# Keeping the x_dbl split and the softplus Relu in PSUM, with the PE job order and bank rotation rearranged to hold those banks longer

A Trainium2 kernel in raw Bass, reviewed for correctness before it was run.

## The reference

~~~python
import numpy as np
import jax
import jax.numpy as jnp
def _softmax(x, axis=-1):
    return jax.nn.softmax(x, axis=axis)
def _gelu(x):
    return jax.nn.gelu(x, approximate=True)
def _silu(x):
    return jax.nn.silu(x)
def _sigmoid(x):
    return jax.nn.sigmoid(x)
def _layernorm(x, axis=-1, eps=1e-05):
    m = jnp.mean(x, axis=axis, keepdims=True)
    v = jnp.var(x, axis=axis, keepdims=True)
    return (x - m) / jnp.sqrt(v + eps)
def _scatter_add(tgt, idx, src, axis=0):
    return tgt.at[idx].add(src)
def _segment_sum(src, seg, n):
    return jax.ops.segment_sum(src, seg, n)
kernel_name = 'mk_prb_d1_jaxref_r8_3d02a6'
def setup_inputs(seed: int=0):
    np.random.seed(seed)
    _w = jnp.asarray
    def _L0_attn_setup():
        import jax, jax.numpy as jnp
        import numpy as np
        D_MODEL = 128
        D_STATE = 16
        EXPAND = 2
        D_INNER = EXPAND * D_MODEL
        BATCH = 8
        SEQ = 256
        def _linear_init(key, fan_in, shape):
            bound = 1.0 / np.sqrt(fan_in)
            return jax.random.uniform(key, shape, jnp.float32, -bound, bound)
        def _silu(v):
            return v * jax.nn.sigmoid(v)
        key = jax.random.key(seed)
        ks = jax.random.split(key, 9)
        x = jax.random.normal(ks[0], (BATCH, SEQ, D_MODEL), jnp.float32)
        W_in = _linear_init(ks[1], D_MODEL, (D_MODEL, 2 * D_INNER))
        b_in = _linear_init(ks[2], D_MODEL, (2 * D_INNER,))
        W_x = _linear_init(ks[3], D_INNER, (D_INNER, 2 * D_STATE))
        b_x = _linear_init(ks[4], D_INNER, (2 * D_STATE,))
        W_dt = _linear_init(ks[5], D_INNER, (D_INNER, D_INNER))
        b_dt = _linear_init(ks[6], D_INNER, (D_INNER,))
        W_out = _linear_init(ks[7], D_INNER, (D_INNER, D_MODEL))
        b_out = _linear_init(ks[8], D_INNER, (D_MODEL,))
        A = jnp.tile(jnp.arange(1, D_STATE + 1, dtype=jnp.float32), (D_INNER, 1))
        A_log = jnp.log(A)
        D_param = jnp.ones((D_INNER,), jnp.float32)
        return dict(x=x, W_in=W_in, b_in=b_in, W_x=W_x, b_x=b_x, W_dt=W_dt, b_dt=b_dt, W_out=W_out, b_out=b_out, A_log=A_log, D_param=D_param)
    _L0_attn_in = _L0_attn_setup()
    def _L0_ffn_setup():
        import jax, jax.numpy as jnp
        import numpy as np
        BEST_K = 2
        def _expert(xf, w1, w3, w2):
            return jax.nn.silu(xf @ w1) * (xf @ w3) @ w2
        key = jax.random.key(seed)
        ks = jax.random.split(key, 9)
        E, S_sh, D, H = (8, 2, 128, 64)
        B, S = (2, 256)
        w = lambda k, shape: jax.random.normal(k, shape, dtype=jnp.float32) * 0.02
        return {'x': jax.random.normal(ks[0], (B, S, D), dtype=jnp.float32), 'router_w': w(ks[1], (D, E)), 'router_b': jnp.zeros((E,), dtype=jnp.float32), 'routed_w1': w(ks[2], (E, D, H)), 'routed_w3': w(ks[3], (E, D, H)), 'routed_w2': w(ks[4], (E, H, D)), 'shared_w1': w(ks[5], (S_sh, D, H)), 'shared_w3': w(ks[6], (S_sh, D, H)), 'shared_w2': w(ks[7], (S_sh, H, D))}
    _L0_ffn_in = _L0_ffn_setup()
    _d = {'L0_attn_x': _L0_attn_in['x'], 'L0_attn_W_in': _L0_attn_in['W_in'], 'L0_attn_b_in': _L0_attn_in['b_in'], 'L0_attn_W_x': _L0_attn_in['W_x'], 'L0_attn_b_x': _L0_attn_in['b_x'], 'L0_attn_W_dt': _L0_attn_in['W_dt'], 'L0_attn_b_dt': _L0_attn_in['b_dt'], 'L0_attn_W_out': _L0_attn_in['W_out'], 'L0_attn_b_out': _L0_attn_in['b_out'], 'L0_attn_A_log': _L0_attn_in['A_log'], 'L0_attn_D_param': _L0_attn_in['D_param'], 'L0_ffn_router_w': _L0_ffn_in['router_w'], 'L0_ffn_router_b': _L0_ffn_in['router_b'], 'L0_ffn_routed_w1': _L0_ffn_in['routed_w1'], 'L0_ffn_routed_w3': _L0_ffn_in['routed_w3'], 'L0_ffn_routed_w2': _L0_ffn_in['routed_w2'], 'L0_ffn_shared_w1': _L0_ffn_in['shared_w1'], 'L0_ffn_shared_w3': _L0_ffn_in['shared_w3'], 'L0_ffn_shared_w2': _L0_ffn_in['shared_w2']}
    _x0 = _d['L0_attn_x']
    _d['L0_attn_x'] = jax.random.normal(jax.random.fold_in(jax.random.key(seed), 1), (2, 2048, 128), dtype=_x0.dtype)
    del _x0
    return _d
def reference(L0_attn_x, L0_attn_W_in, L0_attn_b_in, L0_attn_W_x, L0_attn_b_x, L0_attn_W_dt, L0_attn_b_dt, L0_attn_W_out, L0_attn_b_out, L0_attn_A_log, L0_attn_D_param, L0_ffn_router_w, L0_ffn_router_b, L0_ffn_routed_w1, L0_ffn_routed_w3, L0_ffn_routed_w2, L0_ffn_shared_w1, L0_ffn_shared_w3, L0_ffn_shared_w2):
    def _L0_attn_ref(x, W_in, b_in, W_x, b_x, W_dt, b_dt, W_out, b_out, A_log, D_param):
        import jax, jax.numpy as jnp
        import numpy as np
        D_MODEL = 128
        D_STATE = 16
        EXPAND = 2
        D_INNER = EXPAND * D_MODEL
        BATCH = 8
        SEQ = 256
        def _linear_init(key, fan_in, shape):
            bound = 1.0 / np.sqrt(fan_in)
            return jax.random.uniform(key, shape, jnp.float32, -bound, bound)
        def _silu(v):
            return v * jax.nn.sigmoid(v)
        xz = x @ W_in + b_in
        x_proj, z = jnp.split(xz, 2, axis=-1)
        u = _silu(x_proj)
        A = -jnp.exp(A_log)
        x_dbl = u @ W_x + b_x
        Bm, Cm = jnp.split(x_dbl, 2, axis=-1)
        dt = jax.nn.softplus(u @ W_dt + b_dt)
        uT = jnp.swapaxes(u, 0, 1)
        dtT = jnp.swapaxes(dt, 0, 1)
        BT = jnp.swapaxes(Bm, 0, 1)
        CT = jnp.swapaxes(Cm, 0, 1)
        def step(h, inp):
            u_t, dt_t, B_t, C_t = inp
            dA = jnp.exp(dt_t[..., None] * A)
            h = h * dA + (dt_t * u_t)[..., None] * B_t[:, None, :]
            y_t = jnp.einsum('bds,bs->bd', h, C_t) + D_param * u_t
            return (h, y_t)
        h0 = jnp.zeros((x.shape[0], D_INNER, D_STATE), x.dtype)
        _, yT = jax.lax.scan(step, h0, (uT, dtT, BT, CT))
        y = jnp.swapaxes(yT, 0, 1)
        y = y * _silu(z)
        return y @ W_out + b_out
    def _L0_ffn_ref(x, router_w, router_b, routed_w1, routed_w3, routed_w2, shared_w1, shared_w3, shared_w2):
        import jax, jax.numpy as jnp
        import numpy as np
        BEST_K = 2
        def _expert(xf, w1, w3, w2):
            return jax.nn.silu(xf @ w1) * (xf @ w3) @ w2
        B, S, D = x.shape
        T = B * S
        xf = x.reshape(T, D)
        logits = xf @ router_w + router_b
        topk_vals, topk_idx = jax.lax.top_k(logits, BEST_K)
        sparse = jnp.full_like(logits, -jnp.inf)
        sparse = sparse.at[jnp.arange(T)[:, None], topk_idx].set(topk_vals)
        gates = jax.nn.softmax(sparse, axis=-1)
        routed = jax.vmap(_expert, in_axes=(None, 0, 0, 0))(xf, routed_w1, routed_w3, routed_w2)
        routed_out = jnp.einsum('etd,te->td', routed, gates)
        shared_out = jax.vmap(_expert, in_axes=(None, 0, 0, 0))(xf, shared_w1, shared_w3, shared_w2).sum(axis=0)
        return (routed_out + shared_out).reshape(B, S, D)
    x = L0_attn_x
    xn = _layernorm(x, axis=-1)
    x = x + _L0_attn_ref(xn, L0_attn_W_in, L0_attn_b_in, L0_attn_W_x, L0_attn_b_x, L0_attn_W_dt, L0_attn_b_dt, L0_attn_W_out, L0_attn_b_out, L0_attn_A_log, L0_attn_D_param) + _L0_ffn_ref(xn, L0_ffn_router_w, L0_ffn_router_b, L0_ffn_routed_w1, L0_ffn_routed_w3, L0_ffn_routed_w2, L0_ffn_shared_w1, L0_ffn_shared_w3, L0_ffn_shared_w2)
    return x
_drawn_inputs = setup_inputs
def setup_inputs(seed=0):
    import zlib
    import numpy as np
    out = dict(_drawn_inputs(seed))
    spreads = {'L0_attn_D_param': (1.0, 0.6), 'L0_ffn_router_b': (0.0, 0.8)}
    factors = {'L0_attn_b_in': 7.048,
     'L0_attn_W_x': 8.0,
     'L0_attn_b_x': 8.0,
     'L0_attn_W_dt': 8.0,
     'L0_attn_b_dt': 8.0,
     'L0_attn_A_log': 8.0,
     'L0_ffn_router_w': 8.0,
     'L0_ffn_routed_w1': 8.0,
     'L0_ffn_routed_w3': 8.0,
     'L0_ffn_routed_w2': 8.0,
     'L0_ffn_shared_w1': 8.0,
     'L0_ffn_shared_w3': 8.0,
     'L0_ffn_shared_w2': 8.0,
     'L0_attn_b_out': 7.206}
    for name, (base, spread) in spreads.items():
        noise = np.random.default_rng([zlib.crc32(name.encode()), seed]).standard_normal(out[name].shape)
        drawn = base * np.exp(spread * noise) if base else spread * noise
        out[name] = jnp.asarray(drawn.astype(out[name].dtype))
    for name, factor in factors.items():
        out[name] = (out[name] * factor).astype(out[name].dtype)
    return out
~~~

## The kernel before

This version passed the check below.

Parts that the change does not touch are left out, as marked.

~~~python
import concourse.bass as bass
from concourse import mybir
from contextlib import ExitStack
F32 = mybir.dt.float32
BF16 = mybir.dt.bfloat16
U32 = mybir.dt.uint32
ALU = mybir.AluOpType
ACT = mybir.ActivationFunctionType
EXP_LN_SET = "natural_log_exp_and_others"
P = 128
BATCH, SEQ, D = 2, 2048, 128
INNER, STATES = 256, 16
KD = INNER // P
EXPERTS, SHARED, H = 8, 2, 64
EPT = P // H
RT = EXPERTS // EPT
ET = (EXPERTS + SHARED) // EPT
CHUNK = 512
NT = CHUNK // P
CHUNKS = BATCH * SEQ // CHUNK
CPB = SEQ // CHUNK
PARTS = 3
BC = 2 * STATES
SPREAD = PARTS * (BC + EXPERTS)
EPS = 1e-5
BIG = 3.4028234e38
POOL_B = [1, 3, 5, 7, 10, 12, 14]
DVE_B = [s for s in range(STATES) if s not in POOL_B]
POOL_B_LAST = [5, 11]
DVE_C_LAST = [STATES - 3, STATES - 1]
C_RING, Y_RING, B_RING, BX_DVE_RING, BX_POOL_RING, H_RING = 4, 4, 2, 3, 2, 8
assert 2 * len(POOL_B) % BX_POOL_RING == 0 and 2 * len(DVE_B) % BX_DVE_RING == 0
assert 2 * len(POOL_B) % B_RING == 0
N_FIRST, N_WEIGHTS, N_SMALL = 3, 13 + PARTS, 4
ACT_STEPS, DVE_STEPS = 2 * 4, 2 * 2
SLOT = {"T0": 6, "R0": 7, "Z0": 8, "Z1": 8, "Z2": 9, "Z3": 9, "O0": 10, "X0": 11, "D0": 12, "D1": 13,
        "O1": 14, "O2": 15, "O3": 16, "A0": 17, "A1": 17, "A2": 18, "A3": 18, "A4": 18, "M0": 19, "M1": 19,
        "G0": 20, "M2": 20, "G1": 21, "G2": 21, "M3": 21, "G3": 22, "M4": 22}
JOBS = list(SLOT)
JOB_BANKS = 3
while len(JOBS) % JOB_BANKS:
    JOBS.append("--")
BANK = {job: i % JOB_BANKS for i, job in enumerate(JOBS)}
LOAD_B, SPREAD_B, BX, DECAY, SCAN, LOAD_C, TIMES_C, SUM = 0, 0, -1, -3, -4, -4, -6, -8
STATS, RSTD, NORM, FINISH_Y, TOP2, DIFF, RATIO, TOTAL, GATES, SILU_XZ = 2, 2, 4, 7, 8, 8, 9, 10, 10, 10
SAVE_BC, REST_1, PART_2, REST_2, DTU, SILU_UP = 13, 13, 14, 15, (14, 15), 19
LOAD_X, LOAD_RESIDUAL, SEND = 8, 7, 5
class Chunk:
    def __init__(self, k, turn=None):
        self.k, self.turn, self.parity = k, turn, k % 2
    def __add__(self, d):
        return Chunk(self.k + d, self.turn)
    def count(self, per, more):
        v = per * self.k + more
        return v if self.turn is None else self.turn * (2 * per) + v
    @property
    def index(self):
        return self.count(1, 0)
    def since(self, k):
        return self.turn is not None or self.k >= k
# ... lines 61 to 72 left out
    def pool_c_before(self, s):
        return len([i for i in range(s) if i not in self.dve_c])
    @property
    def first(self):
# ... lines 77 to 113 left out
def mixed_layer_program(nc, x, W_in, b_in, W_x, b_x, W_dt, b_dt, W_out, b_out, A_log, D_param,
# ... lines 115 to 119 left out
    with ctx:
        def sb(name, shape, dt=F32):
            return ctx.enter_context(nc.sbuf_tensor(name, shape, dt))
        def pb(name, shape):
            return ctx.enter_context(nc.psum_tensor(name, shape, F32))
        def sem(name):
            return ctx.enter_context(nc.semaphore(name))
# ... lines 127 to 134 left out
        bias_in = sb("bias_in", [P, 2 * KD])
        bias_x3 = sb("bias_x3", [SPREAD, 1])
        bias_dt = sb("bias_dt", [P, KD])
        bias_out = sb("bias_out", [1, D])
        ones = sb("ones", [1, P])
# ... lines 140 to 143 left out
        ident = sb("ident", [P, P])
        selector = sb("selector", [SPREAD, STATES + RT, P], BF16)
        rows = sb("rows", [SPREAD, STATES + EXPERTS])
        part_mask = sb("part_mask", [SPREAD, 2])
        iota = sb("iota", [P, EXPERTS])
        keep = sb("keep", [P, 2, CHUNKS])
# ... lines 150 to 158 left out
        rstd = sb("rstd", [P, NT])
        minus_mean = sb("minus_mean", [P, NT])
        shift = sb("shift", [P, NT])
        xn = sb("xn", [P, NT, D])
        xn_t = sb("xn_t", [P, CHUNK])
        logits = sb("logits", [P, NT, EXPERTS])
        top = sb("top", [P, NT, 8])
        top_at = sb("top_at", [P, NT, 8], U32)
        top_f = sb("top_f", [P, NT, 2])
        diff = sb("diff", [P, NT])
        ratio = sb("ratio", [P, NT])
        total = sb("total", [P, NT])
        gate = sb("gate", [P, NT, 2])
        pick = sb("pick", [P, NT, 2, EXPERTS])
        gates3 = sb("gates3", [P, NT, PARTS, EXPERTS])
        xz = sb("xz", [P, 2, 2 * KD, CHUNK])
        up = sb("up", [P, ET, CHUNK])
        hid = sb("hid", [P, 2, ET, CHUNK])
        rest = sb("rest", [SPREAD, CHUNK])
        part = sb("part", [SPREAD, CHUNK], BF16)
        parts = sb("parts", [SPREAD, 2, CHUNK], BF16)
        soft = sb("soft", [P, KD, CHUNK])
        dt = sb("dt", [P, 2, KD, CHUNK])
        dtu = sb("dtu", [P, 2, KD, CHUNK])
        yz = sb("yz", [P, KD, CHUNK])
        out_sb = sb("out_sb", [P, NT, D])
        carry = sb("carry", [P, KD, STATES])
        h_ring = sb("h_ring", [P, KD, H_RING, CHUNK])
        bx_dve = sb("bx_dve", [P, BX_DVE_RING, KD, CHUNK])
        bx_pool = sb("bx_pool", [P, BX_POOL_RING, KD, CHUNK])
        b_sb = sb("b_sb", [P, B_RING, CHUNK])
        c_sb = sb("c_sb", [P, C_RING, CHUNK])
        hc = sb("hc", [P, Y_RING, KD, CHUNK])
        y_ps = pb("y_ps", [P, KD, CHUNK])
        decay_ps = pb("decay_ps", [P, KD, CHUNK])
        b_ps = pb("b_ps", [P, CHUNK])
        job_ps = [pb(f"job_ps{i}", [P, CHUNK]) for i in range(JOB_BANKS)]
        last_ps = job_ps + [b_ps]
        assert len(last_ps) == NT
        s_ident = sem("identity_loaded")
        s_first = sem("first_loads")
# ... lines 200 to 214 left out
        s_xnT = sem("xn_t_ready")
        s_R = sem("logits_done")
        s_logits = sem("logits_read")
        s_diff = sem("diff_ready")
        s_top = sem("top_two_found")
        s_ratio = sem("ratio_ready")
        s_total = sem("total_ready")
        s_gate1 = sem("gate_1_ready")
        s_gate2 = sem("gate_2_ready")
        s_pick = sem("picks_weighted")
        s_gates = sem("gates_ready")
        s_Z = sem("in_proj_done")
        s_xz = sem("in_proj_read")
        s_A = sem("w1_done")
        s_up = sem("w1_read")
        s_silu = sem("silu_done")
        s_upsilu = sem("up_silu_done")
        s_X = sem("x_dbl_done")
        s_xdbl = sem("x_dbl_read")
        s_p1 = sem("part1_ready")
        s_r1 = sem("rest1_ready")
        s_p2 = sem("part2_ready")
        s_parts = sem("parts_ready")
        s_D = sem("dt_proj_done")
        s_relu = sem("dt_proj_read")
        s_soft = sem("softplus_ready")
        s_dt = sem("dt_ready")
        s_dtu = sem("dtu_ready")
        s_M = sem("w3_done")
        s_hid = sem("hid_ungated")
        s_gated = sem("hid_gated")
        s_Bps = sem("b_spread")
        s_Gps = sem("gate_spread")
        s_saved = sem("bc_saved")
        s_Bsb = [sem(f"b_loaded_{i}") for i in range(B_RING)]
        s_Csb = [sem(f"c_loaded_{i}") for i in range(C_RING)]
        s_bxd = sem("bx_by_dve")
        s_bxp = sem("bx_by_pool")
        s_decay = sem("decay_ready")
        s_scan = sem("scanned")
        s_carry = sem("carry_ready")
        s_hc = sem("hc_ready")
        s_hc_dve = sem("hc_by_dve")
# ... lines 258 to 277 left out
                    steps.leave(pairs)
            for c in chunks[last + 2:]:
                main(c)
        @block.sync
        def _(sp):
            def load_x(c):
                if c.since(2):
                    sp.wait_ge(s_xn, c.count(1, -1))
                sp.dma_start(x_t[:, c.parity], x_v[c.index]).then_inc(s_x[c.parity], 16)
            def load_residual(c):
                if c.since(1):
                    sp.wait_ge(s_sent, c.count(16, 0))
                sp.dma_start(x_res[:], x_v[c.index]).then_inc(s_res, 16)
            def send(c):
                sp.wait_ge(s_out, c.count(NT, NT))
                sp.dma_start(out_v[c.index], out_sb[:]).then_inc(s_sent, 16)
            def save_bc(n):
                sp.wait_ge(s_xdbl, n.count(1, 1))
                sp.dma_start(bc_rows[n.parity], rest[0:BC, :]).then_inc(s_saved, 16)
            def load_b(c, s):
                k = c.pool_b.index(s)
                if k == 0 and c.turn is None:
                    sp.wait_ge(s_saved, c.count(16, 16))
                if k >= B_RING or c.since(1):
                    sp.wait_ge(s_bxp, c.count(len(POOL_B), k + 1 - B_RING))
                i = ring_slot(c, len(POOL_B), k, B_RING)
                sp.dma_start(b_sb[:, i], bc_rows[c.parity, s:s + 1, :].to_broadcast([P, CHUNK])
                             ).then_inc(s_Bsb[i], 16)
            def load_c(c, s):
                if s >= C_RING or c.since(1):
                    sp.wait_ge(s_hc, c.count(STATES, s + 1 - C_RING))
                sp.dma_start(c_sb[:, s % C_RING],
                             bc_rows[c.parity, STATES + s:STATES + s + 1, :].to_broadcast([P, CHUNK])
                             ).then_inc(s_Csb[s % C_RING], 16)
            def main(c):
                n = c + 1
                for slot in range(STATES):
# ... lines 315 to 328 left out
            load_x(Chunk(0))
            sp.dma_start(ident[:], ident_c).then_inc(s_ident, 16)
            for dst, src in [
                (w_r[:], router_w), (w_in[:], W_in), (iota[:], iota_c),
            ]:
                sp.dma_start(dst, src).then_inc(s_first, 16)
            for dst, src in [
                (w1[:, 0:EXPERTS, :], routed_w1.rearrange("e d h -> d e h")),
                (w1[:, EXPERTS:, :], shared_w1.rearrange("e d h -> d e h")),
                *[(w_x3[:, :, q * BC:(q + 1) * BC], W_x.rearrange("(k p) n -> p k n", p=P)) for q in range(PARTS)],
                (rows[:], rows_c), (part_mask[:], part_mask_c),
                (w_dt[:], W_dt.rearrange("(k p) n -> p k n", p=P)),
                (w3[:, 0:EXPERTS, :], routed_w3.rearrange("e d h -> d e h")),
# ... lines 342 to 347 left out
            ]:
                sp.dma_start(dst, src).then_inc(s_weights, 16)
            load_x(Chunk(1))
            whole_run(sp, main, first=2, last=CHUNKS - 3)
            send(Chunk(CHUNKS - 1))
            sp.wait_ge(s_sent, 16 * CHUNKS)
            sp.wait_ge(s_saved, 16 * CHUNKS)
        @block.gpsimd
        def _(pool):
            def inverse_deviation(n):
                pool.wait_ge(s_stats, n.count(1, 1))
                pool.tensor_tensor(minus_mean[:], mean_var[:, :, 0], minus_one[:], ALU.mult)
                pool.tensor_tensor(var_eps[:], mean_var[:, :, 1], eps[:], ALU.add).then_inc(s_vareps, 1)
                pool.wait_ge(s_vareps, n.count(1, 1))
                pool.tensor_tensor(rstd[:], var_eps[:], minus_half[:], ALU.pow).then_inc(s_rstd, 1)
                pool.wait_ge(s_rstd, n.count(1, 1))
                pool.tensor_tensor(shift[:], minus_mean[:], rstd[:], ALU.mult).then_inc(s_shift, 1)
            def wide(ap):
                return ap.unsqueeze(3).to_broadcast([P, NT, 2, EXPERTS])
# ... lines 367 to 370 left out
            def gates(n):
                pool.wait_ge(s_gate1, n.count(1, 1))
                pool.tensor_tensor(gate[:, :, 1], ratio[:], gate[:, :, 0], ALU.mult).then_inc(s_gate2, 1)
                pool.wait_ge(s_gate2, n.count(1, 1))
                pool.tensor_tensor(pick[:], pick[:], wide(gate[:]), ALU.mult).then_inc(s_pick, 1)
                pool.wait_ge(s_pick, n.count(1, 1))
                for q in range(PARTS):
                    ins = pool.tensor_tensor(gates3[:, :, q], pick[:, :, 0], pick[:, :, 1], ALU.add)
                ins.then_inc(s_gates, 1)
            def make_selectors():
# ... lines 381 to 383 left out
                pool.tensor_copy(selector[:, STATES:].rearrange("r j (e h) -> r (j e) h", e=EPT),
                                 rows[:, STATES:].unsqueeze(2).to_broadcast([SPREAD, EXPERTS, H])).then_inc(s_selector, 1)
            def dt_times_u(n, k):
                pool.wait_ge(s_dt, n.count(KD, k + 1))
                pool.tensor_tensor(dtu[:, n.parity, k], dt[:, n.parity, k], xz[:, n.parity, k],
                                   ALU.mult).then_inc(s_dtu, 1)
            def bx(c, s):
                k = c.pool_b.index(s)
# ... lines 392 to 400 left out
                pool.tensor_tensor(bx_pool[:, ring_slot(c, len(POOL_B), k, BX_POOL_RING)], dtu[:, c.parity],
                                   b_sb[:, i].unsqueeze(1).to_broadcast([P, KD, CHUNK]),
                                   ALU.mult).then_inc(s_bxp, 1)
            def h_times_c(c, s):
                loads = STATES // C_RING
# ... lines 406 to 409 left out
                pool.tensor_tensor(hc[:, s % Y_RING], h_ring[:, :, s % H_RING],
                                   c_sb[:, s % C_RING].unsqueeze(1).to_broadcast([P, KD, CHUNK]),
                                   ALU.mult).then_inc(s_hc, 1)
            def main(c):
                for slot in range(STATES):
# ... lines 415 to 426 left out
                    if slot in DTU and n.real:
                        dt_times_u(n, DTU.index(slot))
                    d, s = at_state(c, slot, TIMES_C)
                    if d.real and s not in d.dve_c:
                        h_times_c(d, s)
            for q in range(PARTS):
                pool.dma_start(bias_x3[q * BC:(q + 1) * BC, :], b_x.rearrange("(n a) -> n a", a=1)
                               ).then_inc(s_biasx, 16)
            pool.memset(minus_half[:], -0.5).then_inc(s_half, 1)
# ... lines 436 to 440 left out
        def _(act):
            steps = Steps()
            def normalise(n):
                act.wait_ge(s_shift, n.count(1, 1))
                for t in range(NT):
                    ins = nc.scalar.activation(xn[:, t], x_t[:, n.parity, t], ACT.Identity,
                                               scale=rstd[:, t:t + 1], bias=shift[:, t:t + 1])
                ins.then_inc(s_xn, 1)
            def transposed_rows(n):
                act.wait_ge(s_T, n.count(1, 1))
                nc.scalar.copy(xn_t[:], job_ps[BANK["T0"]][:]).then_inc(s_xnT, 1)
            def decay_rates():
                act.wait_ge(s_small, 16 * N_SMALL)
                nc.scalar.activation(a_neg[:], a_log[:], ACT.Exp).then_inc(s_a, 1)
                act.wait_ge(s_a, 1)
                nc.scalar.activation(a_neg[:], a_neg[:], ACT.Copy, scale=-1.0).then_inc(s_a, 1)
            def input_projection(n, m):
                if m == 0 and n.since(2):
                    act.wait_ge(s_yz, n.count(1, -1))
                if m == 0 and n.first:
                    decay_rates()
                act.wait_ge(s_Z, n.count(2 * KD, m + 1))
                nc.scalar.activation(xz[:, n.parity, m], job_ps[BANK[f"Z{m}"]][:], ACT.Identity,
                                     bias=bias_in[:, m:m + 1]).then_inc(s_xz, 1)
            def expert_up(n, j):
                act.wait_ge(s_A, n.count(ET, j + 1))
                nc.scalar.copy(up[:, j], job_ps[BANK[f"A{j}"]][:]).then_inc(s_up, 1)
            def first_part(n):
                if n.first:
                    act.wait_ge(s_biasx, 16 * PARTS)
                    act.wait_ge(s_nobias, 1)
                act.wait_ge(s_X, n.count(1, 1))
                nc.scalar.activation(rest[:], job_ps[BANK["X0"]][0:SPREAD, :], ACT.Identity,
                                     bias=bias_x3[:, 0:1]).then_inc(s_xdbl, 1)
                act.wait_ge(s_xdbl, n.count(1, 1))
                nc.scalar.copy(part[:], rest[:]).then_inc(s_p1, 1)
            def second_part(n):
                act.wait_ge(s_r1, n.count(1, 1))
                nc.scalar.copy(part[:], rest[:]).then_inc(s_p2, 1)
            def softplus_begin(n, k):
                ps = job_ps[BANK[f"D{k}"]]
                act.wait_ge(s_D, n.count(KD, k + 1))
                nc.scalar.activation(soft[:, k], ps[:], ACT.Abs, bias=bias_dt[:, k:k + 1]).then_inc(s_act, 1)
                nc.scalar.activation(dt[:, n.parity, k], ps[:], ACT.Relu, bias=bias_dt[:, k:k + 1]).then_inc(s_relu, 1)
            def softplus_end(n, k):
                act.wait_ge(s_act, steps.next())
                nc.scalar.activation(soft[:, k], soft[:, k], ACT.Exp, scale=-1.0).then_inc(s_act, 1)
                act.wait_ge(s_act, steps.next())
                nc.scalar.activation(soft[:, k], soft[:, k], ACT.Ln, bias=1.0).then_inc(s_soft, 1)
            def silu_xz(n):
                act.wait_ge(s_xz, n.count(2 * KD, 2 * KD))
                u, z = xz[:, n.parity, 0:KD], xz[:, n.parity, KD:]
                nc.scalar.activation(u, u, ACT.Silu).then_inc(s_silu, 1)
                nc.scalar.activation(z, z, ACT.Silu).then_inc(s_silu, 1)
                nc.scalar.preload_act_table_set(EXP_LN_SET)
            def silu_up(n):
                act.wait_ge(s_up, n.count(ET, ET))
                nc.scalar.activation(up[:], up[:], ACT.Silu).then_inc(s_upsilu, 1)
                nc.scalar.preload_act_table_set(EXP_LN_SET)
            def gate_ratio(n):
                act.wait_ge(s_diff, n.count(2, 2))
                nc.scalar.activation(ratio[:], diff[:], ACT.Exp).then_inc(s_ratio, 1)
                act.wait_ge(s_ratio, n.count(1, 1))
                nc.scalar.activation(total[:], ratio[:], ACT.Identity, bias=1.0).then_inc(s_total, 1)
            def decay(c, s):
                if s == 0 and c.first:
                    act.wait_ge(s_a, 2)
                for k in range(KD):
                    if s == 0:
                        act.wait_ge(s_dt, c.count(KD, k + 1))
                    if s > 0 or c.since(1):
                        act.wait_ge(s_scan, c.count(KD * STATES, KD * (s - 1) + k + 1))
                    nc.scalar.activation(decay_ps[:, k], dt[:, c.parity, k], ACT.Exp,
                                         scale=a_neg[:, k, s:s + 1]).then_inc(s_decay, 1)
            def evacuate(n, slot):
                for job in JOBS:
                    k = int(job[1]) if job in SLOT else None
                    if SLOT.get(job) != slot - 1:
                        continue
                    if job[0] == "T":
# ... lines 521 to 556 left out
            for dst, src in small:
                act.dma_start(dst, src).then_inc(s_small, 16)
            nc.scalar.preload_act_table_set(EXP_LN_SET)
            whole_run(act, main, steps, ACT_STEPS)
        @block.vector
        def _(dve):
            V = nc.vector
# ... lines 564 to 566 left out
            def norm_stats(n):
                loaded = 16 * (n.k // 2 + 1)
                dve.wait_ge(s_x[n.parity], loaded if n.turn is None else n.turn * 16 + loaded)
                for t in range(NT):
                    ins = V.bn_stats(stats[:, t], x_t[:, n.parity, t])
                ins.then_inc(s_dve, 1)
                dve.wait_ge(s_dve, steps.next())
# ... lines 574 to 577 left out
            def route_top(n):
# ... lines 579 to 581 left out
                dve.wait_ge(s_R, n.count(1, 1))
                V.tensor_tensor(logits[:], job_ps[BANK["R0"]][:, 0:NT * EXPERTS].rearrange("p (t e) -> p t e", t=NT),
                                every_tile(bias_r[:]), ALU.add).then_inc(s_logits, 1)
                dve.wait_ge(s_logits, n.count(1, 1))
                V.memset(seat[:], 0.0)
                for t in range(NT):
                    ins = V.max(top[:, t], logits[:, t])
                ins.then_inc(s_dve, 1)
                dve.wait_ge(s_dve, steps.next())
                V.memset(seat[:], 0.0)
                for t in range(NT):
                    ins = V.max_index(top_at[:, t], top[:, t], logits[:, t])
                ins.then_inc(s_top, 1)
            def first_gate(n):
                dve.wait_ge(s_total, n.count(1, 1))
                V.tensor_tensor(pick[:], iota[:].unsqueeze(1).unsqueeze(1).to_broadcast([P, NT, 2, EXPERTS]),
                                top_f[:].unsqueeze(3).to_broadcast([P, NT, 2, EXPERTS]), ALU.is_equal)
                V.reciprocal(gate[:, :, 0], total[:]).then_inc(s_gate1, 1)
            def take_part_1(n):
                if n.first:
                    dve.wait_ge(s_weights, 16 * N_WEIGHTS)
                dve.wait_ge(s_saved, n.count(16, 16))
                dve.wait_ge(s_p1, n.count(1, 1))
                V.scalar_tensor_tensor(rest[:], part[:], part_mask[:, 0:1], rest[:], ALU.mult, ALU.add).then_inc(s_r1, 1)
            def take_part_2(n):
                dve.wait_ge(s_p2, n.count(1, 1))
                V.scalar_tensor_tensor(parts[:, n.parity], part[:], part_mask[:, 1:2], rest[:],
                                       ALU.mult, ALU.add).then_inc(s_parts, 1)
            def softplus_sum(n, k):
                dve.wait_ge(s_soft, n.count(KD, k + 1))
                V.tensor_tensor(dt[:, n.parity, k], dt[:, n.parity, k], soft[:, k], ALU.add).then_inc(s_dt, 1)
            def hidden(n, j):
                if j == 0:
                    dve.wait_ge(s_upsilu, n.count(1, 1))
                dve.wait_ge(s_M, n.count(ET, j + 1))
                V.tensor_tensor(hid[:, n.parity, j], job_ps[BANK[f"M{j}"]][:], up[:, j], ALU.mult).then_inc(s_hid, 1)
            def gated(n, j):
                dve.wait_ge(s_Gps, n.count(RT, j + 1))
                dve.wait_ge(s_hid, n.count(ET, j + 1))
                V.tensor_tensor(hid[:, n.parity, j], job_ps[BANK[f"G{j}"]][:], hid[:, n.parity, j],
                                ALU.mult).then_inc(s_gated, 1)
            def bx(c, s):
                k = c.dve_b.index(s)
                if k == 0:
                    dve.wait_ge(s_dtu, c.count(KD, KD))
                dve.wait_ge(s_Bps, c.count(len(DVE_B), k + 1))
                before = (c.dve_b if k >= BX_DVE_RING else DVE_B)[k - BX_DVE_RING]
                if k >= BX_DVE_RING:
                    dve.wait_ge(s_scan, c.count(KD * STATES, KD * (before + 1)))
                elif c.since(1):
                    dve.wait_ge(s_scan, c.count(KD * STATES, KD * (before + 1 - STATES)))
                V.tensor_tensor(bx_dve[:, ring_slot(c, len(DVE_B), k, BX_DVE_RING)], b_ps[:].unsqueeze(1).to_broadcast([P, KD, CHUNK]),
                                dtu[:, c.parity], ALU.mult).then_inc(s_bxd, 1)
            def scan(c, s):
                if s in c.pool_b:
                    k = c.pool_b.index(s)
                    bx_s = bx_pool[:, ring_slot(c, len(POOL_B), k, BX_POOL_RING)]
                    dve.wait_ge(s_bxp, c.count(len(POOL_B), k + 1))
                else:
                    k = c.dve_b.index(s)
                    bx_s = bx_dve[:, ring_slot(c, len(DVE_B), k, BX_DVE_RING)]
                    dve.wait_ge(s_bxd, c.count(len(DVE_B), k + 1))
                if s % H_RING == 0:
                    extra = 0 if c.turn is None and c.k == CHUNKS - 1 else s // H_RING
# ... lines 646 to 648 left out
                for d in range(KD):
                    dve.wait_ge(s_decay, c.count(KD * STATES, KD * s + d + 1))
                    V.tensor_tensor_scan(h_ring[:, d, s % H_RING], decay_ps[:, d], bx_s[:, d],
                                         carry[:, d, s:s + 1], ALU.mult, ALU.add).then_inc(s_scan, 1)
            def keep_carry(c, s):
                dve.wait_ge(s_scan, c.count(KD * STATES, KD * (s + 1)))
                following = (c + 1).index
                V.tensor_scalar(carry[:, :, s + 1 - H_RING:s + 1], h_ring[:, :, :, CHUNK - 1],
                                keep[:, 0, bass.ds(following, 1)], keep[:, 1, bass.ds(following, 1)],
                                ALU.max, ALU.min).then_inc(s_carry, 1)
            def h_times_c(c, s):
# ... lines 660 to 663 left out
                V.tensor_tensor(hc[:, s % Y_RING], h_ring[:, :, s % H_RING],
                                c_sb[:, s % C_RING].unsqueeze(1).to_broadcast([P, KD, CHUNK]),
                                ALU.mult).then_inc(s_hc_dve, 1)
            def finish_y(c):
                dve.wait_ge(s_sum, c.count(STATES, STATES))
                for k in range(KD):
                    V.scalar_tensor_tensor(y_ps[:, k], xz[:, c.parity, k], d_par[:, k:k + 1], y_ps[:, k],
                                           ALU.mult, ALU.add).then_inc(s_skip, 1)
                dve.wait_ge(s_skip, c.count(KD, KD))
                V.tensor_tensor(yz[:], y_ps[:], xz[:, c.parity, KD:], ALU.mult).then_inc(s_yz, 1)
            def add_residual(c, t):
                dve.wait_ge(s_O, c.count(NT, t + 1))
                if t == 0:
                    dve.wait_ge(s_res, c.count(16, 16))
                ps = last_ps[t] if c.last else job_ps[BANK[f"O{t}"]]
                V.tensor_tensor(out_sb[:, t], ps[:, 0:D], x_res[:, t], ALU.add).then_inc(s_out, 1)
            def front(n, slot):
                if slot == STATS:
# ... lines 682 to 698 left out
            def main(c):
                n = c + 1
                for slot in range(STATES):
# ... lines 702 to 718 left out
                    for t in range(NT):
                        for m, at in ((c + -1, slot), (c + -2, slot + STATES)):
                            if at == SLOT[f"O{t}"] + 1 and m.real and not m.last:
                                add_residual(m, t)
            V.memset(bias_x3[PARTS * BC:SPREAD, :], 0.0).then_inc(s_nobias, 1)
            V.memset(ones[:], 1.0)
            V.memset(carry[:], 0.0).then_inc(s_carry, 1)
# ... lines 726 to 729 left out
        def _(pe):
            mm = nc.tensor.matmul
            def bank_for(n, job):
                found = job_before(n, job)
                if found:
                    m, before = found
                    kind, j = before[0], int(before[1])
                    if kind == "T":
                        pe.wait_ge(s_xnT, m.count(1, 1))
                    elif kind == "R":
                        pe.wait_ge(s_logits, m.count(1, 1))
                    elif kind == "Z":
                        pe.wait_ge(s_xz, m.count(2 * KD, j + 1))
                    elif kind == "A":
                        pe.wait_ge(s_up, m.count(ET, j + 1))
                    elif kind == "O":
                        pe.wait_ge(s_out, m.count(NT, j + 1 - 2 * NT))
                    elif kind == "X":
                        pe.wait_ge(s_xdbl, m.count(1, 1))
                    elif kind == "D":
                        pe.wait_ge(s_relu, m.count(KD, j + 1))
                    elif kind == "M":
                        pe.wait_ge(s_hid, m.count(ET, j + 1))
                    elif kind == "G":
                        pe.wait_ge(s_gated, m.count(RT, j + 1))
                return job_ps[BANK[job]]
            def project_experts(c, t, ps):
                if t == 0:
                    pe.wait_ge(s_gated, c.count(RT, RT))
                    pe.wait_ge(s_hid, c.count(ET, ET))
                mm(ps, ones[:], bias_out[:], start=True, stop=False)
                for j in range(ET):
                    mm(ps, hid[:, c.parity, j, t * P:(t + 1) * P], w2[:, j], start=False, stop=False)
            def project_scan(c, t, ps):
                if t == 0:
                    pe.wait_ge(s_yz, c.count(1, 1))
                for k in range(KD):
                    ins = mm(ps, yz[:, k, t * P:(t + 1) * P], w_out[:, k], start=False, stop=(k == KD - 1))
                ins.then_inc(s_O, 1)
            def front_job(n, job):
                ps = bank_for(n, job)
                u = xz[:, n.parity]
                kind, j = job[0], int(job[1])
                if kind == "T" and n.first:
                    pe.wait_ge(s_ident, 16)
                if kind == "R" and n.first:
                    pe.wait_ge(s_first, 16 * N_FIRST)
                if kind == "X" and n.first:
                    pe.wait_ge(s_weights, 16 * N_WEIGHTS)
                if kind == "T":
                    pe.wait_ge(s_xn, n.count(1, 1))
                    for t in range(NT):
                        ins = nc.tensor.transpose(ps[:, t * P:(t + 1) * P], xn[:, t], ident[:])
                    ins.then_inc(s_T, 1)
                if kind == "R":
                    pe.wait_ge(s_xnT, n.count(1, 1))
                    for t in range(NT):
                        ins = mm(ps[:, t * EXPERTS:(t + 1) * EXPERTS], xn_t[:, t * P:(t + 1) * P], w_r[:],
                                 start=True, stop=True)
                    ins.then_inc(s_R, 1)
                if kind == "Z":
                    mm(ps[:], w_in[:, j * P:(j + 1) * P], xn_t[:], start=True, stop=True).then_inc(s_Z, 1)
                if kind == "A":
                    mm(ps[:], w1[:, EPT * j:EPT * (j + 1)], xn_t[:], start=True, stop=True).then_inc(s_A, 1)
                if kind == "O":
                    project_experts(n + -2, j, ps[:, 0:D])
                    project_scan(n + -2, j, ps[:, 0:D])
                if kind == "X":
                    pe.wait_ge(s_silu, n.count(2, 1))
                    pe.wait_ge(s_gates, n.count(1, 1))
                    for k in range(KD):
                        mm(ps[0:PARTS * BC, :], w_x3[:, k], u[:, k], start=(k == 0), stop=(k == KD - 1))
# ... lines 802 to 809 left out
                if kind == "M":
                    mm(ps[:], w3[:, EPT * j:EPT * (j + 1)], xn_t[:], start=True, stop=True).then_inc(s_M, 1)
                if kind == "G":
                    pe.wait_ge(s_parts, n.count(1, 1))
                    mm(ps[:], selector[:, STATES + j], parts[:, n.parity], start=True, stop=True).then_inc(s_Gps, 1)
            def spread_b(c, s):
                k = c.dve_b.index(s)
                if k == 0 and c.first:
                    pe.wait_ge(s_selector, 2)
                if k == 0:
                    pe.wait_ge(s_parts, c.count(1, 1))
                if k > 0 or c.since(1):
                    pe.wait_ge(s_bxd, c.count(len(DVE_B), k))
                mm(b_ps[:], selector[:, s], parts[:, c.parity], start=True, stop=True).then_inc(s_Bps, 1)
            def sum_states(c, s):
                if s in c.dve_c:
                    pe.wait_ge(s_hc_dve, c.dve_c.index(s) + 1)
                else:
                    pe.wait_ge(s_hc, c.count(STATES, c.pool_c_before(s) + 1))
                if s == 0 and c.since(1):
                    pe.wait_ge(s_yz, c.count(1, 0))
                for d in range(KD):
                    ins = mm(y_ps[:, d], ident[:], hc[:, s % Y_RING, d], start=(s == 0), stop=(s == STATES - 1))
# ... lines 833 to 837 left out
            def last_output(slot):
                c = Chunk(CHUNKS - 1)
                if slot == 0:
                    pe.wait_ge(s_bxd, c.count(len(DVE_B), len(c.dve_b)))
                    pe.wait_ge(s_out, c.count(NT, 0))
                for t in range(NT):
                    if slot == 0:
# ... lines 845 to 864 left out
_INS = ["L0_attn_x", "L0_attn_W_in", "L0_attn_b_in", "L0_attn_W_x", "L0_attn_b_x", "L0_attn_W_dt", "L0_attn_b_dt",
# ... lines 866 to 868 left out
def _constants(np):
# ... lines 870 to 883 left out
    iota = np.tile(np.arange(EXPERTS, dtype=np.float32), (P, 1))
    return [("ident", np.eye(P, dtype=np.float32)), ("rows", rows), ("part_mask", mask), ("iota", iota),
            ("keep", keep)]
def kernel(**inputs):
# ... lines 888 to 895 left out
    for name, a in list(data.items()) + _constants(_np):
        a = _np.ascontiguousarray(a)
        arrays[f"in_{name}_dram"] = a
        args.append(nc.dram_tensor(f"in_{name}_dram", a.shape, mybir.dt.from_np(a.dtype), kind="ExternalInput").ap())
    args.append(nc.dram_tensor("bc_rows", (2, BC, CHUNK), F32, kind="Internal").ap())
    args.append(nc.dram_tensor("out_dram", (BATCH, SEQ, D), F32, kind="ExternalOutput").ap())
# ... lines 902 to 905 left out
~~~

## The change

The change drops the SBUF copy `rest` and leaves the biased x_dbl rows in their PSUM bank while ScalarE and VectorE split them into three bf16 parts. Only the B and C rows are copied out, to `bc_sb`, for the DMA to `bc_rows`. The softplus Relu is also done in place in its PSUM bank, and VectorE adds it to the log term from there. Because the X0, D0 and D1 banks are now held longer, the jobs are re-slotted (A0 and A2 move up, O1 and O2 move back) and empty entries are put into `JOBS`, so that the next user of each bank comes after its release.

~~~diff
--- before.py
+++ after.py
@@ -32,15 +32,16 @@
 assert 2 * len(POOL_B) % BX_POOL_RING == 0 and 2 * len(DVE_B) % BX_DVE_RING == 0
 assert 2 * len(POOL_B) % B_RING == 0
 N_FIRST, N_WEIGHTS, N_SMALL = 3, 13 + PARTS, 4
 ACT_STEPS, DVE_STEPS = 2 * 4, 2 * 2
-SLOT = {"T0": 6, "R0": 7, "Z0": 8, "Z1": 8, "Z2": 9, "Z3": 9, "O0": 10, "X0": 11, "D0": 12, "D1": 13,
-        "O1": 14, "O2": 15, "O3": 16, "A0": 17, "A1": 17, "A2": 18, "A3": 18, "A4": 18, "M0": 19, "M1": 19,
+SLOT = {"T0": 6, "R0": 7, "Z0": 8, "Z1": 8, "Z2": 9, "Z3": 9, "O0": 10, "A0": 10, "X0": 11, "D0": 12, "D1": 13,
+        "O1": 15, "O2": 16, "O3": 16, "A1": 17, "A2": 17, "A3": 18, "A4": 18, "M0": 19, "M1": 19,
         "G0": 20, "M2": 20, "G1": 21, "G2": 21, "M3": 21, "G3": 22, "M4": 22}
 JOBS = list(SLOT)
 JOB_BANKS = 3
-while len(JOBS) % JOB_BANKS:
-    JOBS.append("--")
+JOBS[1:1] = ["--", "--"]
+JOBS.insert(JOBS.index("D1") + 1, "--")
+assert len(JOBS) % JOB_BANKS == 0
 BANK = {job: i % JOB_BANKS for i, job in enumerate(JOBS)}
 LOAD_B, SPREAD_B, BX, DECAY, SCAN, LOAD_C, TIMES_C, SUM = 0, 0, -1, -3, -4, -4, -6, -8
 STATS, RSTD, NORM, FINISH_Y, TOP2, DIFF, RATIO, TOTAL, GATES, SILU_XZ = 2, 2, 4, 7, 8, 8, 9, 10, 10, 10
 SAVE_BC, REST_1, PART_2, REST_2, DTU, SILU_UP = 13, 13, 14, 15, (14, 15), 19
@@ -173,9 +174,9 @@
         gates3 = sb("gates3", [P, NT, PARTS, EXPERTS])
         xz = sb("xz", [P, 2, 2 * KD, CHUNK])
         up = sb("up", [P, ET, CHUNK])
         hid = sb("hid", [P, 2, ET, CHUNK])
-        rest = sb("rest", [SPREAD, CHUNK])
+        bc_sb = sb("bc_sb", [BC, CHUNK])
         part = sb("part", [SPREAD, CHUNK], BF16)
         parts = sb("parts", [SPREAD, 2, CHUNK], BF16)
         soft = sb("soft", [P, KD, CHUNK])
         dt = sb("dt", [P, 2, KD, CHUNK])
@@ -229,15 +230,15 @@
         s_up = sem("w1_read")
         s_silu = sem("silu_done")
         s_upsilu = sem("up_silu_done")
         s_X = sem("x_dbl_done")
-        s_xdbl = sem("x_dbl_read")
+        s_biased = sem("x_dbl_biased")
+        s_xdbl = sem("bc_copied")
         s_p1 = sem("part1_ready")
         s_r1 = sem("rest1_ready")
         s_p2 = sem("part2_ready")
         s_parts = sem("parts_ready")
         s_D = sem("dt_proj_done")
-        s_relu = sem("dt_proj_read")
         s_soft = sem("softplus_ready")
         s_dt = sem("dt_ready")
         s_dtu = sem("dtu_ready")
         s_M = sem("w3_done")
@@ -292,9 +293,9 @@
                 sp.wait_ge(s_out, c.count(NT, NT))
                 sp.dma_start(out_v[c.index], out_sb[:]).then_inc(s_sent, 16)
             def save_bc(n):
                 sp.wait_ge(s_xdbl, n.count(1, 1))
-                sp.dma_start(bc_rows[n.parity], rest[0:BC, :]).then_inc(s_saved, 16)
+                sp.dma_start(bc_rows[n.parity], bc_sb[:]).then_inc(s_saved, 16)
             def load_b(c, s):
                 k = c.pool_b.index(s)
                 if k == 0 and c.turn is None:
                     sp.wait_ge(s_saved, c.count(16, 16))
@@ -465,24 +466,25 @@
             def expert_up(n, j):
                 act.wait_ge(s_A, n.count(ET, j + 1))
                 nc.scalar.copy(up[:, j], job_ps[BANK[f"A{j}"]][:]).then_inc(s_up, 1)
             def first_part(n):
+                ps = job_ps[BANK["X0"]][0:SPREAD, :]
                 if n.first:
                     act.wait_ge(s_biasx, 16 * PARTS)
                     act.wait_ge(s_nobias, 1)
                 act.wait_ge(s_X, n.count(1, 1))
-                nc.scalar.activation(rest[:], job_ps[BANK["X0"]][0:SPREAD, :], ACT.Identity,
-                                     bias=bias_x3[:, 0:1]).then_inc(s_xdbl, 1)
-                act.wait_ge(s_xdbl, n.count(1, 1))
-                nc.scalar.copy(part[:], rest[:]).then_inc(s_p1, 1)
+                nc.scalar.activation(ps, ps, ACT.Identity, bias=bias_x3[:, 0:1]).then_inc(s_biased, 1)
+                act.wait_ge(s_biased, n.count(1, 1))
+                nc.scalar.copy(bc_sb[:], ps[0:BC, :]).then_inc(s_xdbl, 1)
+                nc.scalar.copy(part[:], ps).then_inc(s_p1, 1)
             def second_part(n):
                 act.wait_ge(s_r1, n.count(1, 1))
-                nc.scalar.copy(part[:], rest[:]).then_inc(s_p2, 1)
+                nc.scalar.copy(part[:], job_ps[BANK["X0"]][0:SPREAD, :]).then_inc(s_p2, 1)
             def softplus_begin(n, k):
                 ps = job_ps[BANK[f"D{k}"]]
                 act.wait_ge(s_D, n.count(KD, k + 1))
                 nc.scalar.activation(soft[:, k], ps[:], ACT.Abs, bias=bias_dt[:, k:k + 1]).then_inc(s_act, 1)
-                nc.scalar.activation(dt[:, n.parity, k], ps[:], ACT.Relu, bias=bias_dt[:, k:k + 1]).then_inc(s_relu, 1)
+                nc.scalar.activation(ps[:], ps[:], ACT.Relu, bias=bias_dt[:, k:k + 1])
             def softplus_end(n, k):
                 act.wait_ge(s_act, steps.next())
                 nc.scalar.activation(soft[:, k], soft[:, k], ACT.Exp, scale=-1.0).then_inc(s_act, 1)
                 act.wait_ge(s_act, steps.next())
@@ -597,20 +599,21 @@
                 V.tensor_tensor(pick[:], iota[:].unsqueeze(1).unsqueeze(1).to_broadcast([P, NT, 2, EXPERTS]),
                                 top_f[:].unsqueeze(3).to_broadcast([P, NT, 2, EXPERTS]), ALU.is_equal)
                 V.reciprocal(gate[:, :, 0], total[:]).then_inc(s_gate1, 1)
             def take_part_1(n):
+                ps = job_ps[BANK["X0"]][0:SPREAD, :]
                 if n.first:
                     dve.wait_ge(s_weights, 16 * N_WEIGHTS)
                 dve.wait_ge(s_saved, n.count(16, 16))
                 dve.wait_ge(s_p1, n.count(1, 1))
-                V.scalar_tensor_tensor(rest[:], part[:], part_mask[:, 0:1], rest[:], ALU.mult, ALU.add).then_inc(s_r1, 1)
+                V.scalar_tensor_tensor(ps, part[:], part_mask[:, 0:1], ps, ALU.mult, ALU.add).then_inc(s_r1, 1)
             def take_part_2(n):
                 dve.wait_ge(s_p2, n.count(1, 1))
-                V.scalar_tensor_tensor(parts[:, n.parity], part[:], part_mask[:, 1:2], rest[:],
+                V.scalar_tensor_tensor(parts[:, n.parity], part[:], part_mask[:, 1:2], job_ps[BANK["X0"]][0:SPREAD, :],
                                        ALU.mult, ALU.add).then_inc(s_parts, 1)
             def softplus_sum(n, k):
                 dve.wait_ge(s_soft, n.count(KD, k + 1))
-                V.tensor_tensor(dt[:, n.parity, k], dt[:, n.parity, k], soft[:, k], ALU.add).then_inc(s_dt, 1)
+                V.tensor_tensor(dt[:, n.parity, k], job_ps[BANK[f"D{k}"]][:], soft[:, k], ALU.add).then_inc(s_dt, 1)
             def hidden(n, j):
                 if j == 0:
                     dve.wait_ge(s_upsilu, n.count(1, 1))
                 dve.wait_ge(s_M, n.count(ET, j + 1))
@@ -744,11 +747,11 @@
                         pe.wait_ge(s_up, m.count(ET, j + 1))
                     elif kind == "O":
                         pe.wait_ge(s_out, m.count(NT, j + 1 - 2 * NT))
                     elif kind == "X":
-                        pe.wait_ge(s_xdbl, m.count(1, 1))
+                        pe.wait_ge(s_parts, m.count(1, 1))
                     elif kind == "D":
-                        pe.wait_ge(s_relu, m.count(KD, j + 1))
+                        pe.wait_ge(s_dt, m.count(KD, j + 1))
                     elif kind == "M":
                         pe.wait_ge(s_hid, m.count(ET, j + 1))
                     elif kind == "G":
                         pe.wait_ge(s_gated, m.count(RT, j + 1))
~~~

## The check

The check is the build for the chip, then a run in the instruction-level simulator with its race detector on. The run must end, and the outputs must be finite and agree with the reference within bounds. The ways it can end:

A. it passes
B. a data race: two accesses to the same memory (SBUF, PSUM or DRAM) that nothing orders, a PSUM bank conflict among them
C. a semaphore race: a wait that different increments can meet, or an increment or clear that is not ordered with a wait and can change what the wait sees
D. deadlock or hang: instructions wait on each other for ever, whether the build finds the cycle, the simulator stops, or the run times out
E. NaN or inf turns up in an output or on the way
F. wrong values: finite, but they differ from the reference by more than the check allows
G. a read of memory that was never written or still holds another tile's data, or an access out of bounds
H. the build refuses the kernel: no space, an operand or instruction that the hardware rules do not allow, or a check of the builder such as low-precision accumulation
I. the chip stops the program with an error

## The review, before the run

**Bank rotation.** There are 27 jobs plus three "--", so 30 entries.
- Bank 0: T0, R0, Z2, A0, D1, O2, A2, M0, M2, M3.
- Bank 1: Z0, Z3, X0, "--", O3, A3, M1, G1, G3.
- Bank 2: Z1, O0, D0, O1, A1, A4, G0, G2, M4.

`evacuate` already tolerates "--". `job_before` is not shown, but the old padding loop implies that it skips "--" too.

**X0 bank.**
- PE writes it, then ScalarE biases it in place and waits on `s_biased` before both copies.
- VectorE overwrites it after `s_p1` and `s_saved`, ScalarE reads it after `s_r1`, and VectorE reads it after `s_p2`.
- O3 (or A3 while O is not yet real) waits on `s_parts`. Safe.

**`bc_sb`.** The save waits on `s_xdbl`. The next overwrite follows `second_part`, whose `s_r1` comes from a VectorE step that waited on `s_saved`. Safe.

**D0 and D1 banks.** The Relu has no increment of its own, but the later Ln on the same in-order engine raises `s_soft`. VectorE reads after that, and O1 and O2 wait on `s_dt`. Safe.

**`dt`.** VectorE is now its only writer. Earlier readers of the same parity are behind `s_decay` and `s_dtu`, which VectorE has already waited on. Safe.

**`up[:, 0]`.** It is now written at slot 11. T0 waits for M3's `s_hid` of the previous chunk (count 4), so that chunk's `hidden(·, 0)` has finished. Safe.

**Operands.** All engine writes into PSUM are fp32, and each VectorE instruction has one PSUM tensor input. `bc_sb` takes no more space than `rest`, and the semaphore count is unchanged. The arithmetic is the same.

**Progress.** D1 at slot 13 waits for A0's evacuation at slot 11. O1 at 15 and O2 and O3 at 16 wait on the dt sums and on `take_part_2` at 15. No cycle is visible.

**Least trusted place: A0 in the first chunk.** A0 moved from slot 17 to slot 10, ahead of X0 at slot 11. It runs `mm(ps[:], w1[:, EPT * j:EPT * (j + 1)], xn_t[:], ...)`, and `w1` is filled by two DMAs counted on `s_weights`. The only wait PE makes for those is `if kind == "X" and n.first: pe.wait_ge(s_weights, 16 * N_WEIGHTS)`. Before the change X0 came first and covered every A job. Now A0 of chunk 0 is issued before that wait.

Could another wait cover it indirectly?
- Before A0, PE has waited on `s_ident` and on `s_first`, which is 3 × 16 for `w_r`, `w_in` and `iota` only.
- It has also waited on `s_xn`, `s_xnT`, `s_logits` (through Z2's bank) and `s_xz` at count 3 (through A0's bank).
- `s_xn` comes from the statistics chain, which depends on `s_x`.
- `s_xz` comes from ScalarE, which waits on `s_small`.
- VectorE's visible wait on `s_weights` is in `take_part_1`, at slot 13 or later.
- `iota` sits among the first loads precisely because routing runs ahead of the weights, so `route_top` should not wait on `s_weights` for `bias_r`.
- O0, the other job at slot 10, is not real for chunk 0.

Issue order on SP does not help. The Trainium skill's "DMA: Bandwidth & Descriptors" states that DMAs sharing a queue are not ordered in completion, and that only the full semaphore count shows the data has landed. `s_first` reaching 48 says nothing about `w1`.

The data has probably landed by then, since normalisation, transpose and the Z matmuls take a while. That makes NaN or wrong values less likely than a race report: PE's read of `w1` is unordered with the SP DMA writes. The remaining doubt is a wait in hidden lines, such as an early `make_selectors` or the wait inside `route_top`.

Chances: A 10, B 80, C 1, D 2, E 1, F 1, G 4, H 1, I 0.

Forecast: B.

## The result

The version failed with a data race.

~~~text
RaceCondition: Single-core race (core 0)
READ(w1) without proper synchronization with prior op WRITE(w1) that updates weights_loaded to 16, but this READ only waited on weights_loaded >= 0. The prior op is SDMA packets on HWDGE queue of SP (qSPDynamicHW) engines 0,1,2,3,4,5,6,7,8,9,10,11,12,13,14,15 (#5 on engine 0).
Prior Instruction I-57 :  SP DMACopy out=[dt.float32@w1_set:[[640, 128], [64, 8], [1, 64]]] in=[dt.float32@in_L0_ffn_routed_w1_dram_set:[[64, 128], [8192, 8], [1, 64]]] queue=qSPDynamicHW mode=Copy oob_is_err=True cce_op=AluOpType.bypass single_packet=False ant_dge_precooked=True  update:S[weights_loaded]+=16
Current Instruction I-3520 :  PE Matmult wait:S[in_proj_read]>=3 out=[dt.float32@job_ps0_set:[[512, 128], [1, 512]]] in=[dt.float32@xn_t_set:[[512, 128], [1, 512]], dt.float32@w1_set:[[640, 128], [1, 128]]] start_tensor_calc=True stop_tensor_calc=True tile_size=(128, 128) tile_position=(0, 0)  update:S[w1_done]++1
~~~

## The repair

A later version passed the same check. Against the failing version:

~~~diff
--- before.py
+++ after.py
@@ -771,19 +771,19 @@
                 ins.then_inc(s_O, 1)
             def front_job(n, job):
                 ps = bank_for(n, job)
                 u = xz[:, n.parity]
                 kind, j = job[0], int(job[1])
                 if kind == "T" and n.first:
                     pe.wait_ge(s_ident, 16)
                 if kind == "R" and n.first:
                     pe.wait_ge(s_first, 16 * N_FIRST)
-                if kind == "X" and n.first:
+                if kind == "A" and j == 0 and n.first:
                     pe.wait_ge(s_weights, 16 * N_WEIGHTS)
                 if kind == "T":
                     pe.wait_ge(s_xn, n.count(1, 1))
                     for t in range(NT):
                         ins = nc.tensor.transpose(ps[:, t * P:(t + 1) * P], xn[:, t], ident[:])
                     ins.then_inc(s_T, 1)
                 if kind == "R":
                     pe.wait_ge(s_xnT, n.count(1, 1))
                     for t in range(NT):
~~~

## Why

**The fault.** The new `SLOT` puts "A0" at 10 and leaves "X0" at 11. In the version before, "A0" stood at 17, behind "X0". The A jobs read the expert weights: `mm(ps[:], w1[:, EPT * j:EPT * (j + 1)], xn_t[:], start=True, stop=True)`. `w1` is filled by two DMAs on SP, each with `.then_inc(s_weights, 16)`. In the lines printed, PE waits for those loads in one place only: `if kind == "X" and n.first:` followed by `pe.wait_ge(s_weights, 16 * N_WEIGHTS)`. That wait covered every A job only because X0 was issued before them. Moving A0 one slot ahead of X0 took A0 of the first chunk out from under it.

**The tool's message, counted out.** With the three "--" entries, `JOBS` begins T0, --, --, R0, Z0, Z1, Z2, Z3, O0, A0. A0 has index 9, so its bank is 9 % 3 = 0, which is `job_ps0`. The earlier job in bank 0 is Z2 at index 6, so `bank_for` issues `pe.wait_ge(s_xz, m.count(2 * KD, j + 1))`. For chunk 0 that is 4·0 + 3 = 3. The reported matmul carries `wait:S[in_proj_read]>=3`, writes `job_ps0` and reads 128 columns from the start of `w1`. It is therefore A0 of chunk 0.

Those columns are experts 0 and 1, which lie inside `w1[:, 0:EXPERTS, :]`. The conflicting write is accordingly the `routed_w1` load. It is the first of the 16 loads on `s_weights`, so it takes `weights_loaded` to 16. The checker found that PE had waited only for `weights_loaded >= 0`, which means no wait on it, direct or through another engine. `s_first` at 48 covers `w_r`, `w_in` and `iota` alone.

**The repair.** One condition changes, to `if kind == "A" and j == 0 and n.first:`. PE now waits for 16 × 16 = 256 before A0 of the first chunk. PE's matmuls run in program order, so the remaining A jobs, and the X, D, M and O jobs that use other weights, come after the same wait. No later chunk needs it, because the weights are loaded once.

This is a cure, not a silencing: the read is now held until every weight load has landed. The full count is the right one for a semaphore shared by sixteen loads. The Trainium skill's "DMA: Bandwidth & Descriptors" says that loads sharing a semaphore can fill each other's counts, so a wait for 16 or 32 would not prove that `w1` is complete.

**What had no part in it.** The repaired version differs from the failing one in that condition only, and it passed. The in-place bias and Relu in PSUM, `bc_sb`, the waits on `s_parts` and `s_dt`, and the new bank rotation therefore stand under this check.

**Not settled.** The run does not show whether the read would have met stale bytes; the report is about missing order. Whether PE now idles longer before A0 is not shown. A separate semaphore for the two `w1` loads would let A0 start without the other weights, provided the wait for those stays ahead of X0 (not run).

## On a chip

Yes, it can do harm: PE and the DMA engines run independently, and the skill's DMA page says that data is known to have landed only at the full semaphore count, so A0 of the first chunk could multiply by `w1` bytes not yet loaded and give wrong values for experts 0 and 1. Whether it would happen depends on timing, since layer norm, the transpose and the first matmuls run in between; no chip run is shown.

## The review in hindsight

The review named the fault and the letter. The deciding step was to ask, for the one job that moved ahead of another, which wait had covered its operands: "Before the change X0 came first and covered every A job. Now A0 of chunk 0 is issued before that wait." It then listed the waits PE had passed by that point in the printed code, `s_ident`, `s_first`, `s_xn`, `s_xnT`, `s_logits` and `s_xz`, and followed `s_xn`, `s_xz` and, less firmly, `s_logits` to their producers to see whether any carried `s_weights`. The tool's `weights_loaded >= 0` confirms that none did.

It also separated the missing order from the likely timing, and so chose a race over wrong values. The count it gave, `s_xz` at 3 through A0's bank, is the wait printed on the reported matmul. Its safe verdicts on the PSUM changes are borne out by the repaired version, which keeps all of them.

One step was softer than the rest: that `route_top` does not wait on `s_weights` was inferred from `iota` being among the first loads. The review marked that as part of its remaining doubt, beside an early `make_selectors`.

## What to carry to other kernels

A wait for one-time loads, placed under the job that happened to come first, protects later jobs on that engine through program order, and not the jobs issued before it. When a change moves a job earlier, list every operand the job reads and find the wait that now precedes it on that engine in the first trip. Move the wait to the new first reader, and wait for the full count when several loads share one semaphore.
